# A change to a kernel

A Trainium2 kernel in raw Bass. Each change is traced through the code before it is run; then its result is given, and at the end why.

## The inputs

The reference program's inputs, by name, type and shape:

~~~text
x: float32 [6250, 256]
src: int32 [100000]
dst: int32 [100000]
edge_weight: float32 [100000]
L0_gnn_W: float32 [256, 256]
L0_gnn_b: float32 [256]
L0_mix_Wq: float32 [256, 256]
L0_mix_Wkv: float32 [512, 256]
L0_mix_Wproj: float32 [256, 256]
L0_mix_bproj: float32 [256]
L0_ffn_Wg: float32 [8, 256]
L0_ffn_bg: float32 [8]
L0_ffn_W1: float32 [8, 1024, 256]
L0_ffn_b1: float32 [8, 1024]
L0_ffn_W2: float32 [8, 256, 1024]
L0_ffn_b2: float32 [8, 256]
~~~

## The kernel

This version passes the check below. Parts that the changes do not touch are left out, as marked.

~~~python
import numpy as np
import concourse.bass as bass
from concourse import mybir
from contextlib import ExitStack
F32, F16, I32, U32, U16 = (mybir.dt.float32, mybir.dt.float16, mybir.dt.int32, mybir.dt.uint32, mybir.dt.uint16)
ALU = mybir.AluOpType
ACT = mybir.ActivationFunctionType
AX = mybir.AxisListType
P = 128
N, D = 6250, 256
NT = -(-N // P)
TAIL = N - (NT - 1) * P
NP = NT * P
E = 100000
EF = E // P
EC = EF + 1
ER = E - EF * P
ETM = (E + NT * (P - 1)) // P
UG, HG, QG = 12, 6, 4
ET = -(-ETM // (2 * UG)) * 2 * UG
W = 3
US = 17
assert EC % (2 * US) == 0
NE, H, TOP = 8, 1024, 2
MT = (TOP * N + NE * (P - 1)) // P
HB = H // P
DH = D // P
# ... lines 28 to 30 left out
MISC = 3924
CH = DH * NE * H // 1024
class Arena:
    def __init__(self, t, cols):
        self.t, self.at, self.cols = t, 0, cols
    def take(self, n, dt=F32):
        words = n if dt in (F32, I32, U32) else -(-n // 2)
        words += words % 2
        a = self.t[:, self.at:self.at + words]
        self.at += words
        assert self.at <= self.cols, (self.at, self.cols)
        return (a if dt == F32 else a.bitcast(dt))[:, 0:n]
class Core:
    pass
def matrix(a, n, m):
    return a.rearrange("p (n m) -> p n m", n=n, m=m)
# ... lines 47 to 50 left out
        self.before = self.n + self.k
# ... lines 52 to 55 left out
    def add(self, ins):
        self.k += 1
        ins.then_inc(self.sem, 1)
    def sync(self):
        self.e.wait_ge(self.sem, self.n + self.k)
    def link(self, ins):
        self.add(ins)
        self.sync()
def build(nc, A, out, stage=9):
    ctx = ExitStack()
    with ctx:
        c = Core()
        c.sem = lambda name: ctx.enter_context(nc.semaphore(name))
        sb = lambda name, n, dt=F32: ctx.enter_context(nc.sbuf_tensor(name, [P, n], dt))
        c.acc = sb("acc", NT * D)
        c.big = sb("big", 4 * 8192)
        c.rec = sb("rec", ET * W, I32)
        c.pos = sb("pos", ET, I32)
        c.misc = sb("misc", MISC)
        k = Arena(sb("consts", 424), 424)
        c.ident = k.take(P)
        c.ident16 = k.take(P, F16)
        c.before = k.take(P, F16)
        c.column = k.take(P)
        c.idx = [k.take(UG, I32) for _ in range(2)]
        c.spare = k.take(8)
        c.valid = k.take(1)
        c.scale = k.take(2)
        c.descale = k.take(2)
        ps = ctx.enter_context(nc.psum_tensor("ps", [P, 8 * 512], F32))
        c.bank = [ps[:, 512 * i:512 * i + 512] for i in range(8)]
        c.wide = [ps[:, 1024 * i:1024 * i + 1024] for i in range(4)]
        wide16 = c.big[:, :].bitcast(F16)
        c.w1 = [wide16[:, part * 16384:(part + 1) * 16384] for part in range(2)]
        c.w2 = wide16[:, 32768:65536]
        c.w2_parts = c.w2.rearrange("p (n a d) -> p n a d", a=2, d=D)
        c.acc3 = matrix(c.acc[:, :], NT, D)
        dram = lambda name, shape, dt=F32: nc.dram_tensor(name, shape, dt).ap()
        c.rec_d = dram("rec_d", (P * ET, W), I32)
# ... lines 95 to 101 stand in the diff
        if stage >= 3:
            graph(nc, c)
        if stage >= 4:
            route(nc, c, A)
            experts(nc, c, A)
            combine(nc, c, A, out)
        else:
            dump(nc, c, out, stage)
def dump(nc, c, out, stage):
    s = c.sem("dump")
    with nc.Block() as block:
        @block.sync
        def _(e):
            if stage == 1:
                e.dma_start(out[0:512, :].rearrange("(p a) d -> p (a d)", p=P)[:, 0:782], c.pos[:, 0:782].bitcast(F32)).then_inc(s, 16)
                e.wait_ge(s, 16)
            else:
                e.dma_start(out[0:(NT - 1) * P, :].rearrange("(t p) d -> p t d", p=P), c.acc3[:, 0:NT - 1, :]).then_inc(s, 16)
                e.wait_ge(s, 16)
                e.dma_start(out[(NT - 1) * P:N, :], c.acc3[0:TAIL, NT - 1, :]).then_inc(s, 16)
                e.wait_ge(s, 32)
def rank(nc, c, A):
    big, acc = Arena(c.big, 32768), Arena(c.acc, NT * D)
# ... lines 125 to 131 left out
    ones, upto, base = (acc.take(EC) for _ in range(3))
# ... lines 133 to 135 left out
    number = big.take(64)
# ... lines 137 to 145 left out
    s_load, s_out = (c.sem("rank_" + n) for n in ("load", "out"))
    s_preset, s_blank, s_k, s_hot, s_cnt, s_til, s_sta, s_end, s_row, s_base, s_pre, s_pos, s_rec, s_c, s_g, s_blkrow = (
        c.sem("rank_" + n) for n in ("preset", "blank", "consts", "hot", "counts", "tiles", "starts",
# ... lines 149 to 151 left out
    one = lambda a: a.rearrange("p (a t) -> p a t", a=1)
# ... lines 153 to 164 left out
    with nc.Block() as block:
        @block.sync
        def _(e):
            for t, a in inputs:
                e.dma_start(t[:, 0:EF], a[0:EF * P].rearrange("(p t) -> p t", p=P)).then_inc(s_load, 16)
            e.wait_ge(s_preset, 3)
            for t, a in inputs:
                e.dma_start(t[0:ER, EF:EC], a[EF * P:E].rearrange("(p t) -> p t", t=1)).then_inc(s_load, 16)
            e.wait_ge(s_blank, 2)
            e.dma_start(c.rec_d.rearrange("(p t) w -> p (t w)", p=P), blanks.rearrange("p t w -> p (t w)")).then_inc(s_out, 16)
            e.wait_ge(s_blkrow, 1)
            e.dma_start(c.blk_d, blk_row[0:1, :]).then_inc(s_out, 16)
            e.wait_ge(s_out, 32)
        @block.gpsimd
        def _(e):
            g = Chain(e, s_g)
            iota = lambda t, n: g.add(e.iota(t, pattern=[[1, n]], base=0, channel_multiplier=0,
                                             allow_small_or_imprecise_dtypes=True))
            select = lambda t, op, base, pattern, by: e.affine_select(
                out=t, in_=t, compare_op=op, fill=0.0, base=base, pattern=pattern, channel_multiplier=by).then_inc(s_k, 1)
# ... lines 185 to 202 left out
        def _(e):
            v = Chain(e, s_c)
            e.memset(src[:, EF:EC], NP + P).then_inc(s_preset, 1)
# ... lines 206 to 213 left out
            e.tensor_copy(c.ident16, c.ident).then_inc(s_k, 1)
            e.tensor_copy(c.before, before_f).then_inc(s_k, 1)
            e.tensor_scalar(pick256, pick1, 256.0, None, ALU.mult).then_inc(s_k, 1)
# ... lines 217 to 219 left out
            with e.Fori(0, NT // 7) as i:
                for u in range(7):
                    b = i * 7 + u
                    e.tensor_scalar(onehot[:, bass.ds(b, 1), :], one(blk16), number[:, bass.ds(b, 1)], None,
                                    ALU.is_equal).then_inc(s_hot, 1)
# ... lines 225 to 244 left out
            e.tensor_scalar(blk_row[0:1, :], row[0:1, 0:ET], float(D), None, ALU.mult).then_inc(s_blkrow, 1)
# ... lines 246 to 253 left out
        def _(e):
# ... lines 255 to 273 left out
            places(e, 0, 0, False)
            places(e, 1, 1, False)
            with e.Fori(1, (NT - 1) // 2) as i:
                for u in range(2):
                    places(e, i * 2 + u, u, True)
            places(e, NT - 1, 0, True)
class Step:
    def __init__(self, j, u, more=True):
        self.j, self.u, self.more, self.i = j, u, more, j * 2 + u
        self.zero = isinstance(j, int) and j == u == 0
        self.fresh = isinstance(j, int) and j == 0
# ... lines 285 to 290 stand in the diff
    assert steps % 2
    body(Step(0, 0))
    body(Step(0, 1))
    with e.Fori(1, steps // 2) as j:
        if chain:
            chain.enter(j - 1, 2 * per)
        for u in range(2):
            body(Step(j, u))
    if chain:
        chain.leave(steps // 2 - 1)
    body(Step(steps // 2, 0, False))
def carry(e, g, spare):
    g.sync()
    g.add(e.tensor_tensor(spare[:, 4:6], spare[:, 0:2], spare[:, 2:4], ALU.add))
def stats(e, v, c, st, mean, var, s_var):
# ... lines 306 to 317 left out
    e.scalar_tensor_tensor(out=var, in0=st[:, :, 0], scalar=1.0 / D, in1=var, op0=ALU.mult, op1=ALU.add).then_inc(s_var, 1)
def mix(nc, c, A):
    big, misc = Arena(c.big, 32768), Arena(c.misc, MISC)
# ... lines 321 to 328 left out
    xT = [matrix(big.take(D), DH, P) for _ in range(2)]
    low, ex = big.take(2 * D), big.take(2 * D)
# ... lines 331 to 335 left out
    bias, ones, zeros = big.take(D), big.take(P), big.take(D + 4)
    valid = c.valid
    most = big.take(6)
    most2, clamp, s_f, both = (big.take(4) for _ in range(4))
# ... lines 340 to 343 left out
    big.at = 24576
    raw = big.take(8192)
    to = [misc.take(US, I32) for _ in range(2)]
    what = [misc.take(US * W, I32) for _ in range(2)]
    spare = c.spare
    part = [misc.take(1024) for _ in range(2)]
    S = lambda name: c.sem("mix_" + name)
    s_x, s_x0, s_w, s_raw, s_red, s_v, s_g, s_std = map(S, (
        "x", "x0", "weights", "raw", "reduced", "vector", "gpsimd", "std"))
    s_sc = [S("scatter0"), S("scatter1")]
    s_xn, s_tr, s_xt, s_qk, s_vz, s_low, s_ex, s_kf, s_vo, s_zo, s_ctx = map(S, (
# ... lines 355 to 373 left out
    def norm(e, s):
        if not s.fresh:
            e.wait_ge(s_tr, s.i - 1)
        e.tensor_scalar(xn[s.u], c.acc3[:, bass.ds(s.i, 1), :], mean[:, bass.ds(s.i, 1)], rstd[:, bass.ds(s.i, 1)],
                        ALU.subtract, ALU.mult).then_inc(s_xn, 1)
    def features(e, s):
# ... lines 380 to 382 left out
        e.tensor_scalar(low, qk_ps[s.u], 0.0, None, ALU.min).then_inc(s_low, 1)
# ... lines 384 to 388 left out
        e.scalar_tensor_tensor(out=qT[:, :, bass.ds(s.i * P, P)], in0=matrix(qk_ps[s.u][:, 0:D], DH, P), scalar=0.0,
                               in1=matrix(ex[:, 0:D], DH, P), op0=ALU.max, op1=ALU.add).then_inc(s_kf, 1)
# ... lines 391 to 394 left out
    def xt_copy(e, s):
# ... lines 396 to 398 left out
        e.copy(xT[s.u], matrix(tr_ps[s.u][:, 0:D], DH, P)).then_inc(s_xt, 1)
    def copies(e, s):
        if s.more:
            xt_copy(e, s.next())
        e.wait_ge(s_low, s.i + 1)
        if not s.zero:
            e.wait_ge(s_kf, s.i)
        e.activation(ex, low, ACT.Exp).then_inc(s_ex, 1)
# ... lines 407 to 412 left out
        e.copy(vo[s.u][:, :, 0:P], matrix(vz_ps[s.u][:, 0:D], DH, P)).then_inc(s_vo, 1)
        if not s.fresh:
            e.wait_ge(s_zs[s.u], 16 * s.j)
        e.copy(zo[s.u], vz_ps[s.u][:, D:2 * D]).then_inc(s_zo, 1)
    def turn(e, s):
        e.wait_ge(s_xn, s.i + 1)
        if not s.fresh:
            e.wait_ge(s_xt, s.i - 1)
# ... lines 421 to 423 left out
    def project(e, s):
        if s.more:
            turn(e, s.next())
        e.wait_ge(s_xt, s.i + 1)
# ... lines 428 to 464 left out
    with nc.Block() as block:
        @block.sync
        def _(e):
# ... lines 468 to 482 left out
            def store(s):
                e.wait_ge(s_zo, s.i + 1)
                e.dma_start(c.z_d[bass.ds(s.i * P, P), :], zo[s.u]).then_inc(s_zs[s.u], 16)
# ... lines 486 to 489 left out
            for layer, name in enumerate(("w1T", "w2T")):
                def load(k, u):
                    e.dma_start(part[u], flat[name][:, bass.ds(k * 1024, 1024)]).then_inc(s_part[u], 16)
# ... lines 493 to 502 left out
        def _(e):
# ... lines 504 to 507 left out
            e.affine_select(out=valid, in_=valid, compare_op=ALU.is_gt, fill=0.0, base=TAIL,
                            pattern=[[0, 1]], channel_multiplier=-1).then_inc(s_k, 1)
            rec = matrix(c.rec[:, 0:EC * W], EC, W)
            def scatter(j, first, tail=False):
                for u in range(2):
                    if not first:
                        e.wait_ge(s_sc[u], 16 * US * j)
                    at = (j * 2 + u) * US
                    g.add(e.tensor_copy(to[u], c.pos[:, bass.ds(at, US)]))
                    g.add(e.tensor_copy(matrix(what[u], US, W), rec[:, bass.ds(at, US), :]))
                    carry(e, g, spare)
                    for n in range(US):
                        k = ER if tail and u == 1 and n == US - 1 else P
                        e.indirect_dma_start(out=c.rec_d, out_offset=bass.IndirectOffsetOnAxis(ap=to[u][0:k, n:n + 1], axis=0),
                                             in_=what[u][0:k, n * W:n * W + W], in_offset=None).then_inc(s_sc[u], 16)
# ... lines 523 to 532 left out
        def _(e):
# ... lines 534 to 583 left out
            e.tensor_scalar(both[0:2, 2:4], c.ident[0:2, 0:2], s_f[0:2, 1:2], None, ALU.mult).then_inc(s_mr, 1)
# ... lines 585 to 590 left out
            def low_part(layer, j, u):
                k = j * 2 + u
                e.wait_ge(s_hi, CH * layer + k + 1)
                e.scalar_tensor_tensor(out=pieces(layer, 1, k), in0=shaped(layer, part[u]), scalar=c.scale[:, layer:layer + 1],
                                       in1=pieces(layer, 0, k), op0=ALU.mult, op1=ALU.subtract).then_inc(s_lo, 1)
# ... lines 596 to 600 left out
        def _(e):
            e.wait_ge(s_var, 1)
            e.activation(std, var, ACT.Sqrt).then_inc(s_std, 1)
            xt_copy(e, Step(0, 0))
            e.wait_ge(s_k, 1)
            e.wait_ge(s_ones, 4)
            paired(e, NT, lambda s: copies(e, s))
            e.wait_ge(s_scale, 1)
            for layer in range(2):
                with e.Fori(0, CH // 2) as j:
                    for u in range(2):
                        k = j * 2 + u
                        e.wait_ge(s_part[u], 16 * (CH // 2 * layer + j + 1))
                        e.activation(pieces(layer, 0, k), shaped(layer, part[u]), ACT.Copy,
                                     scale=c.scale[:, layer:layer + 1]).then_inc(s_hi, 1)
        @block.tensor
        def _(e):
            e.wait_ge(s_w, 16 * 7)
            e.wait_ge(s_ones, 4)
            e.matmul(ctx_ps, zeros[:, 0:P], matrix(zeros[:, 0:DH * (P + 1)], DH, P + 1), start=True, stop=False)
            turn(e, Step(0, 0))
            paired(e, NT, lambda s: project(e, s))
            context_sum(e, Step(NT // 2, 0))
            e.matmul(ctx_ps, zeros[:, 0:P], matrix(zeros[:, 0:DH * (P + 1)], DH, P + 1), start=False, stop=True).then_inc(s_ctx, 1)
            e.wait_ge(s_bd, 1)
            e.wait_ge(s_zo, NT)
            attend(e, Step(0, 0))
            paired(e, NT, lambda s: out_proj(e, s))
            e.wait_ge(s_bmax, 1)
            e.transpose(c.bank[7][0:2, 0:P], most2, c.ident).then_inc(s_mt, 1)
            e.wait_ge(s_mr, 1)
            e.matmul(c.bank[7][:, 256:260], ones[0:2, :], both[0:2, :], start=True, stop=True).then_inc(s_mb, 1)
def graph(nc, c):
    misc = Arena(c.misc, MISC)
    rows = [misc.take(D) for _ in range(UG)]
# ... lines 636 to 639 left out
    S = lambda name: c.sem("graph_" + name)
    s_rec, s_near, s_idx, s_blk, s_g = map(S, ("rec", "near", "idx", "blk", "gpsimd"))
    s_row, s_mm, s_add = ([S(f"{name}{k}") for k in range(UG)] for name in ("row", "mm", "add"))
    s_hot = S("hot")
    idx, spare = c.idx, c.spare
    with nc.Block() as block:
        @block.sync
        def _(e):
            e.dma_start(c.rec[:, :], c.rec_d.rearrange("(p t) w -> p (t w)", p=P)).then_inc(s_rec, 16)
            e.dma_start(c.pos[0:1, :], c.blk_d).then_inc(s_blk, 16)
        def fetch(e, q, u):
            part = slice(u * UG, (u + 1) * UG) if isinstance(q, int) else bass.ds(q * UG, UG)
            e.copy(idx[u], rec[:, part, 0]).then_inc(s_idx, 1)
            e.copy(near[u], rec_f[:, part, 1:3]).then_inc(s_near, 1)
        @block.scalar
        def _(e):
            e.wait_ge(s_rec, 16)
            fetch(e, 0, 0)
            fetch(e, 1, 1)
            with e.Fori(1, turns // 2) as j:
                for u in range(2):
                    q = j * 2 + u
                    e.wait_ge(s_mm[UG - 1], q - 1)
                    fetch(e, q, u)
        def gather(e, g, q, u):
            for k in range(UG):
                if k % QG == 0:
                    if k == 0:
                        e.wait_ge(s_idx, q + 1)
                    if not (isinstance(q, int) and q == 0):
                        e.wait_ge(s_mm[k + QG - 1], q)
                    carry(e, g, spare)
                e.indirect_dma_start(out=rows[k], out_offset=None, in_=c.z_d,
                                     in_offset=bass.IndirectOffsetOnAxis(ap=idx[u][:, k:k + 1], axis=0)).then_inc(s_row[k], 16)
        @block.gpsimd
        def _(e):
            g = Chain(e, s_g)
            gather(e, g, 0, 0)
            gather(e, g, 1, 1)
            with e.Fori(1, turns // 2) as j:
                g.enter(j - 1, 2 * UG // QG)
                for u in range(2):
                    gather(e, g, j * 2 + u, u)
            g.leave(turns // 2 - 1)
        def one_hot(e, u, k):
            e.tensor_scalar(hot[k % HG], c.column, near[u][:, k, 0:1], near[u][:, k, 1:2],
                            ALU.is_equal, ALU.mult).then_inc(s_hot, 1)
        @block.vector
        def _(e):
# ... lines 689 to 692 left out
            def turn(q, u, more=True):
                _, starts = nc.values_load_multi_w_load_instructions(
                    c.pos[0:1, bass.ds(q * UG, UG)], engines=[mybir.EngineType.DVE], min_val=0, max_val=(NT - 1) * D)
                for k in range(UG):
# ... lines 697 to 709 left out
                    e.tensor_tensor(rows_of, rows_of, c.bank[k % HG][:, 0:D], ALU.add).then_inc(s_add[k], 1)
# ... lines 711 to 718 left out
        def _(e):
            with e.Fori(0, turns) as q:
                for k in range(UG):
                    e.wait_ge(s_hot, q * UG + k + 1)
                    e.wait_ge(s_row[k], 16 * (q + 1))
                    e.matmul(c.bank[k % HG][:, 0:D], hot[k % HG], rows[k], start=True, stop=True).then_inc(s_mm[k], 1)
def route(nc, c, A):
    misc, more, pos = Arena(c.misc, MISC), Arena(c.rec, ET * W), Arena(c.pos, ET)
    more.t = c.rec[:, :].bitcast(F32)
    pos.t = c.pos[:, :].bitcast(F32)
    c.prob = [pos.take(NT) for _ in range(TOP)]
# ... lines 730 to 735 stand in the diff
    scores = matrix(more.take(NT * NE), NT, NE)
    shared = more.at
    wg = matrix(more.take(DH * NE), DH, NE)
    bg, ones = more.take(NE), more.take(P)
    xn = [misc.take(D) for _ in range(2)]
    xT = [matrix(misc.take(D), DH, P) for _ in range(2)]
    tok = [misc.take(2 * D, F16) for _ in range(2)]
    S = lambda name: c.sem("route_" + name)
    s_w, s_v, s_var, s_std, s_ones, s_xn, s_tr, s_xt, s_gate, s_hi, s_lo = map(S, (
        "weights", "vector", "var", "std", "ones", "xn", "tr", "xt", "gate", "hi", "lo"))
    s_score = S("score")
    s_st = [S("store0"), S("store1")]
    def score(e, s):
        e.wait_ge(s_gate, s.i + 1)
        e.copy(scores[:, bass.ds(s.i, 1), :], g_ps[s.u][:, 0:NE].rearrange("p (a t) -> p a t", a=1)).then_inc(s_score, 1)
    tr_ps, g_ps = [c.bank[4], c.bank[5]], [c.bank[0], c.bank[1]]
    def norm(e, s):
# ... lines 753 to 755 left out
        e.tensor_scalar(xn[s.u], c.acc3[:, bass.ds(s.i, 1), :], mean[:, bass.ds(s.i, 1)], rstd[:, bass.ds(s.i, 1)],
                        ALU.subtract, ALU.mult).then_inc(s_xn, 1)
    def turn(e, s):
        e.wait_ge(s_xn, s.i + 1)
        if not s.fresh:
            e.wait_ge(s_xt, s.i - 1)
# ... lines 762 to 764 left out
    def gate(e, s):
        if s.more:
            turn(e, s.next())
        e.wait_ge(s_xt, s.i + 1)
# ... lines 769 to 773 left out
    with nc.Block() as block:
        @block.sync
        def _(e):
            e.dma_start(wg, A["gate_wT"]).then_inc(s_w, 16)
            e.dma_start(bg[0:1, :], A["gate_b"]).then_inc(s_w, 16)
            def store(s):
                e.wait_ge(s_lo, s.i + 1)
                e.dma_start(c.tok_d[bass.ds(s.i * P, P), :], tok[s.u]).then_inc(s_st[s.u], 16)
            paired(e, NT, store)
            e.wait_ge(s_st[0], 16 * (NT // 2 + 1))
            e.wait_ge(s_st[1], 16 * (NT // 2))
        @block.vector
        def _(e):
            v = Chain(e, s_v)
            e.memset(ones, 1.0).then_inc(s_ones, 1)
            stats(e, v, c, st, mean, var, s_var)
            e.wait_ge(s_std, 1)
            v.link(e.reciprocal(rstd, std))
            norm(e, Step(0, 0))
            def split(s):
                if s.more:
                    norm(e, s.next())
                e.wait_ge(s_hi, s.i + 1)
                e.tensor_tensor(tok[s.u][:, D:2 * D], xn[s.u], tok[s.u][:, 0:D], ALU.subtract).then_inc(s_lo, 1)
            paired(e, NT, split)
        @block.scalar
        def _(e):
            e.wait_ge(s_var, 1)
            e.activation(std, var, ACT.Sqrt).then_inc(s_std, 1)
            def copies(s):
                e.wait_ge(s_tr, s.i + 1)
                if not s.fresh:
                    e.wait_ge(s_gate, s.i - 1)
                e.copy(xT[s.u], matrix(tr_ps[s.u][:, 0:D], DH, P)).then_inc(s_xt, 1)
                if not s.fresh:
                    e.wait_ge(s_st[s.u], 16 * s.j)
                e.copy(tok[s.u][:, 0:D], xn[s.u]).then_inc(s_hi, 1)
                if not s.zero:
                    score(e, s.prev())
            paired(e, NT, copies)
            score(e, Step(NT // 2, 0))
        @block.tensor
        def _(e):
            e.wait_ge(s_w, 32)
            e.wait_ge(s_ones, 1)
            turn(e, Step(0, 0))
            paired(e, NT, lambda s: gate(e, s))
    misc.at = 0
    more.at = shared
    share = c.share
# ... lines 824 to 826 left out
    slots, after = matrix(misc.take(NE * NT), NE, NT), matrix(misc.take(NE * NT), NE, NT)
# ... lines 828 to 830 left out
    last_e, past, tiles, ends, shift = (misc.take(NE) for _ in range(5))
# ... lines 832 to 843 left out
    with nc.Block() as block:
        @block.vector
        def _(e):
# ... lines 847 to 893 left out
            v.link(e.memset(c.experts, 0))
            v.add(e.tensor_copy(c.experts[:, 1:, 0], order[:, 1:MT - 1:2]))
            v.add(e.tensor_copy(c.experts[:, :, 1], order[:, 0:MT:2]))
            v.add(e.tensor_copy(c.experts[:, 0:MT // 2, 2], order[:, 1:MT:2]))
        @block.scalar
        def _(e):
            e.wait_ge(s_gap, 1)
            e.activation(ex, gap, ACT.Exp).then_inc(s_ex, 1)
        @block.tensor
        def _(e):
            e.wait_ge(s_mask, 1)
# ... lines 905 to 912 stand in the diff
    hot_tile = [matrix(misc.take(7 * MT), 7, MT) for _ in range(2)]
    who = c.bank[2][:, 0:MT]
    s_n, s_c3, s_rows = map(S, ("number", "chain3", "rows"))
    s_used = [S("used0"), S("used1")]
# ... lines 917 to 929 stand in the diff
                v.link(e.tensor_copy(flat(tile_f[k]), part))
            def hots(g, first=False):
                some = lambda a: a[:, bass.ds(g, 1), :].rearrange("p a (t b) -> p (a t) b", b=1)
                for k in range(TOP):
                    if not first:
                        e.wait_ge(s_used[k], g)
                    v.add(e.tensor_tensor(hot_row[k], c.column.rearrange("p (a t) -> p a t", a=1).to_broadcast([P, 7, P]),
# ... lines 937 to 943 stand in the diff
                hots(g)
# ... lines 945 to 951 stand in the diff
                for k in range(TOP):
                    e.wait_ge(s_rows, g * TOP + k + 1)
                    for n in range(7):
                        l = e.matmul(who, hot_row[k][:, n, :], hot_tile[k][:, n, :], start=start and k == n == 0,
                                     stop=stop and k == TOP - 1 and n == 6)
                    l.then_inc(s_used[k], 1)
            sums(0, start=True)
            with e.Fori(1, NT // 7 - 1) as g:
                sums(g)
            sums(NT // 7 - 1, stop=True)
def experts(nc, c, A):
    misc, more = Arena(c.misc, MISC), Arena(c.rec, ET * W)
    more.t = c.rec[:, :].bitcast(F32)
    xs = [misc.take(2 * D, F16) for _ in range(2)]
    xT = [matrix(misc.take(2 * D, F16), 2 * DH, P) for _ in range(2)]
    y, y2 = ([misc.take(D) for _ in range(2)] for _ in range(2))
    bias = misc.take(H, F16)
    select = misc.take(NE * P, F16)
    more.at = NT * NE
    at_high = more.at
    high, low = ([matrix(more.take(H, F16), HB, P) for _ in range(2)] for _ in range(2))
    bias_f = more.t[:, at_high:at_high + H]
    S = lambda name: c.sem("experts_" + name)
    s_y2 = S("y2")
# ... lines 976 to 988 stand in the diff
            e.wait_ge(s_xt, s.i - 1)
# ... lines 990 to 1021 stand in the diff
            if not s.fresh and n == 0:
                e.wait_ge(s_out, s.i - 1)
            part = slice(n * half, (n + 1) * half)
            e.activation(high[s.u][:, part, :], h_ps[s.u][:, part, :], ACT.Relu).then_inc(s_high, 1)
    def result(e, s):
        e.wait_ge(s_out, s.i + 1)
        if not s.fresh:
            e.wait_ge(s_ys[s.u], 16 * s.j)
        e.activation(y2[s.u], y_ps[s.u][:, D:2 * D], ACT.Copy, scale=c.descale[:, 1:2]).then_inc(s_y2, 1)
    def total(e, s):
        e.wait_ge(s_y2, s.i + 1)
        e.scalar_tensor_tensor(out=y[s.u], in0=y_ps[s.u][:, 0:D], scalar=c.descale[:, 1:2], in1=y2[s.u],
                               op0=ALU.mult, op1=ALU.add).then_inc(s_y, 1)
    with nc.Block() as block:
        @block.sync
        def _(e):
# ... lines 1038 to 1049 stand in the diff
            e.wait_ge(s_sel, 1)
            for n, base in enumerate((0, -32)):
                e.affine_select(out=matrix(select, NE, P), in_=matrix(select, NE, P), compare_op=ALU.not_equal, fill=1.0,
                                base=base, pattern=[[-1, NE], [0, P]], channel_multiplier=1).then_inc(s_sel, 1)
                e.wait_ge(s_sel, n + 2)
            g = Chain(e, s_g)
# ... lines 1056 to 1066 stand in the diff
            e.wait_ge(s_b0, 2)
            e.activation(bias[0:NE, :], bias_f[0:NE, :], ACT.Copy, scale=c.scale[0:NE, 0:1]).then_inc(s_bh, 1)
            e.activation(bias[32:32 + NE, :], bias_f[32:32 + NE, :], ACT.Copy, scale=c.scale[32:32 + NE, 0:1]).then_inc(s_bh, 1)
            def step(s):
                e.wait_ge(s_tr, s.i + 1)
                if not s.fresh:
                    e.wait_ge(s_h, 2 * s.i - 2)
                e.copy(xT[s.u], tr_ps[s.u]).then_inc(s_xt, 1)
                if not s.zero:
                    relu(e, s.prev())
                    if not s.first2:
                        result(e, s.prev().prev())
# ... lines 1079 to 1083 left out
        def _(e):
            e.memset(bias_f, 0.0).then_inc(s_b0, 1)
            e.memset(bias, 0.0).then_inc(s_b0, 1)
            e.wait_ge(s_bh, 2)
            e.scalar_tensor_tensor(out=bias[32:32 + NE, :], in0=bias_f[32:32 + NE, :], scalar=c.scale[32:32 + NE, 0:1],
                                   in1=bias[32:32 + NE, :], op0=ALU.mult, op1=ALU.subtract).then_inc(s_bias, 1)
            def rest(s):
                for n in range(2):
                    e.wait_ge(s_high, 2 * s.i + 1 + n)
                    if not s.fresh and n == 0:
                        e.wait_ge(s_out, s.i - 1)
                    part = slice(n * half, (n + 1) * half)
                    e.scalar_tensor_tensor(out=low[s.u][:, part, :], in0=h_ps[s.u][:, part, :], scalar=0.0,
                                           in1=high[s.u][:, part, :], op0=ALU.max, op1=ALU.subtract).then_inc(s_low, 1)
# ... lines 1098 to 1100 left out
            total(e, Step(MT // 2 - 1, 1))
            total(e, Step(MT // 2, 0))
        @block.tensor
        def _(e):
            e.wait_ge(s_bias, 1)
            e.wait_ge(s_sel, 3)
            turn(e, Step(0, 0))
            known = {}
            def step(s):
                if s.u == 0:
                    _, x = nc.values_load_multi_w_load_instructions(
                        c.experts[0:1, bass.ds(s.j, 1), 0:3], engines=[mybir.EngineType.PE], min_val=0, max_val=NE - 1)
# ... lines 1113 to 1201 stand in the diff
    import numpy as _np
    import concourse.bacc as _bacc
    from concourse import mybir as _mybir
    from concourse.bass_utils import run_bass_kernel_spmd as _run
    a = {k.replace("L0_", ""): _np.asarray(v) for k, v in inputs.items()}
    rows = lambda w: w.reshape(DH, P, -1).transpose(1, 0, 2)
    lay = {"x": a["x"], "src": a["src"], "dst": a["dst"], "edge_weight": a["edge_weight"],
           "gnn_wT": rows(a["gnn_W"].T), "gnn_b": a["gnn_b"].reshape(1, D),
           "q_wT": rows(a["mix_Wq"].T), "kv_wT": rows(a["mix_Wkv"].T),
           "proj_wT": rows(a["mix_Wproj"].T), "proj_b": a["mix_bproj"].reshape(1, D),
           "gate_wT": rows(a["ffn_Wg"].T), "gate_b": a["ffn_bg"].reshape(1, NE),
           "w1T": a["ffn_W1"].transpose(2, 0, 1).reshape(DH, P, NE * H).transpose(1, 0, 2),
# ... lines 1214 to 1226 left out
~~~

## The check

Each version is built for the chip and then run in the instruction-level simulator with its race detector on. The run must end, and the outputs must be finite and agree with the reference within bounds. A version can fail by a data race, a semaphore race, a deadlock, NaN or inf, wrong values, a read of memory that it has not written, or a refusal by the build. The simulator fills memory that was never written with NaN and refuses most reads of bytes that still belong to an earlier tile.

## Change 1, to the kernel above

~~~diff
--- before.py
+++ after.py
@@ -95,7 +95,7 @@
         c.blk_d = dram("blk_d", (1, ET), I32)
         c.z_d = dram("z_d", (NP, D))
         c.tok_d = dram("tok_d", (NP, 2 * D), F16)
-        c.y_d = dram("y_d", (MT * P, D))
+        c.y_d = dram("y_d", (TOP * NP + MT * P, D))
         rank(nc, c, A)
         if stage >= 2:
             mix(nc, c, A)
@@ -285,6 +285,8 @@
         self.first2 = self.fresh
     def next(self):
         return Step(self.j + self.u, 1 - self.u)
+    def later(self, n):
+        return Step(self.j + n // 2, self.u)
     def prev(self):
         return Step(self.j - 1 + self.u, 1 - self.u)
 def paired(e, steps, body, chain=None, per=0):
@@ -730,6 +732,7 @@
     c.slot = [pos.take(NT, I32) for _ in range(TOP)]
     c.experts = matrix(pos.take((MT + 1) * 2, I32), (MT + 1) // 2, 4)
     c.token = pos.take(MT, I32)
+    c.dest = pos.take(MT, I32)
     c.share = matrix(more.take(NT * NE), NT, NE)
     st = matrix(more.take(NT * 6), NT, 6)
     mean, var, std, rstd = (more.take(NT) for _ in range(4))
@@ -905,8 +908,10 @@
             e.wait_ge(s_c, 1)
             e.matmul(flat(above), c.before, flat(mask16), start=True, stop=True)
             e.matmul(flat(sums), ones16, flat(mask16), start=True, stop=True).then_inc(s_cnt, 1)
-    misc.at = 0
-    number = misc.take(NT)
+    misc.at, more.at = 0, shared
+    number = [misc.take(NT) for _ in range(TOP)]
+    nowhere = more.take(MT)
+    empty, row_of = more.take(MT), more.take(MT)
     row_f, tile_f = ([matrix(misc.take(NT), NT // 7, 7) for _ in range(TOP)] for _ in range(2))
     part = misc.take(NT, I32)
     hot_row = [matrix(misc.take(7 * P), 7, P) for _ in range(2)]
@@ -917,13 +922,17 @@
     with nc.Block() as block:
         @block.gpsimd
         def _(e):
-            e.iota(number, pattern=[[P, NT]], base=0, channel_multiplier=1, allow_small_or_imprecise_dtypes=True).then_inc(s_n, 1)
+            for k in range(TOP):
+                e.iota(number[k], pattern=[[TOP * P, NT]], base=k + 1, channel_multiplier=TOP,
+                       allow_small_or_imprecise_dtypes=True).then_inc(s_n, 1)
+            e.iota(nowhere, pattern=[[P, MT]], base=TOP * NP, channel_multiplier=1,
+                   allow_small_or_imprecise_dtypes=True).then_inc(s_n, 1)
         @block.vector
         def _(e):
             v = Chain(e, s_c3)
-            e.wait_ge(s_n, 1)
-            v.link(e.tensor_tensor(number[:, NT - 1:NT], number[:, NT - 1:NT], c.valid, ALU.mult))
+            e.wait_ge(s_n, TOP + 1)
             for k in range(TOP):
+                v.add(e.tensor_tensor(number[k][:, NT - 1:NT], number[k][:, NT - 1:NT], c.valid, ALU.mult))
                 v.link(e.tensor_scalar(part, c.slot[k], P - 1, None, ALU.bitwise_and))
                 v.link(e.tensor_copy(flat(row_f[k]), part))
                 v.link(e.tensor_scalar(part, c.slot[k], 7, None, ALU.logical_shift_right))
@@ -937,7 +946,7 @@
                                           some(row_f[k]).to_broadcast([P, 7, P]), ALU.is_equal))
                     v.link(e.tensor_tensor(hot_tile[k], c.column[:, 0:MT].rearrange("p (a t) -> p a t", a=1).to_broadcast([P, 7, MT]),
                                            some(tile_f[k]).to_broadcast([P, 7, MT]), ALU.is_equal))
-                    e.tensor_tensor(hot_tile[k], hot_tile[k], some(matrix(number, NT // 7, 7)).to_broadcast([P, 7, MT]), ALU.mult).then_inc(s_rows, 1)
+                    e.tensor_tensor(hot_tile[k], hot_tile[k], some(matrix(number[k], NT // 7, 7)).to_broadcast([P, 7, MT]), ALU.mult).then_inc(s_rows, 1)
             hots(0, True)
             with e.Fori(1, NT // 7) as g:
                 v.enter(g - 1, 2 * TOP)
@@ -945,7 +954,14 @@
             v.leave(NT // 7 - 1)
             for k in range(TOP):
                 e.wait_ge(s_used[k], NT // 7)
-            e.tensor_copy(c.token, who)
+            v.add(e.tensor_scalar(empty, who, 0.0, None, ALU.is_equal))
+            v.sync()
+            v.add(e.tensor_tensor(nowhere, empty, nowhere, ALU.mult))
+            v.link(e.scalar_tensor_tensor(out=row_of, in0=who, scalar=-1.0, in1=empty, op0=ALU.add, op1=ALU.add))
+            v.link(e.tensor_copy(c.dest, row_of))
+            v.add(e.tensor_scalar(c.token, c.dest, TOP // 2, None, ALU.logical_shift_right))
+            v.link(e.tensor_tensor(row_of, row_of, nowhere, ALU.add))
+            v.link(e.tensor_copy(c.dest, row_of))
         @block.tensor
         def _(e):
             def sums(g, start=False, stop=False):
@@ -976,13 +992,15 @@
     s_b, s_b0, s_bh, s_bias, s_sel, s_tr, s_xt, s_h, s_high, s_low, s_y, s_out = map(S, (
         "b1", "b1_0", "b1_high", "bias", "select", "tr", "xt", "h", "high", "low", "y", "out"))
     s_g = S("gpsimd")
-    at = [misc.take(1, I32) for _ in range(2)]
+    at, to = ([misc.take(1, I32) for _ in range(2)] for _ in range(2))
+    AHEAD = 4
     s_xs, s_ys = [S("xs0"), S("xs1")], [S("ystore0"), S("ystore1")]
     tr_ps = [matrix(c.bank[u][:, 0:D].bitcast(F16), 2 * DH, P) for u in range(2)]
     h_ps = [matrix(c.wide[1 + u], HB, P) for u in range(2)]
     y_ps = [c.bank[6], c.bank[7]]
     half = HB // 2
     w1h, w1l = c.w1
+    BEHIND = ((), (), (0,), (1,), (2,), (3, 4), (5,), (6, 7))
     def turn(e, s):
         e.wait_ge(s_xs[s.u], 16 * (s.j + 1))
         if not s.fresh:
@@ -990,32 +1008,33 @@
         for n in range(2 * DH):
             l = e.transpose(tr_ps[s.u][:, n, :], xs[s.u][:, n * P:n * P + P], c.ident16)
         l.then_inc(s_tr, 1)
-    def first(e, s, x):
-        e.wait_ge(s_xt, s.i + 1)
-        for m in range(HB):
-            if not s.fresh and m % half == 0:
-                e.wait_ge(s_low, 2 * s.i - 3 + m // half)
-            o = h_ps[s.u][:, m, :]
-            e.matmul(o, bias[:, m * P:m * P + P], select[:, bass.ds(x * P, P)], start=True, stop=False)
-            for h in range(DH):
-                at = bass.ds(x * H + (h * NE * H + m * P), P)
-                e.matmul(o, w1h[:, at], xT[s.u][:, h, :], start=False, stop=False)
-                e.matmul(o, w1h[:, at], xT[s.u][:, DH + h, :], start=False, stop=False)
-                l = e.matmul(o, w1l[:, at], xT[s.u][:, h, :], start=False, stop=h == DH - 1)
-            if m % half == half - 1:
-                l.then_inc(s_h, 1)
-    def second(e, s, x):
-        e.wait_ge(s_low, 2 * s.i + 2)
-        if not s.fresh:
+    def first(e, s, x, m):
+        if m == 0:
+            e.wait_ge(s_xt, s.i + 1)
+        if not s.fresh and m % half == 0:
+            e.wait_ge(s_low, 2 * s.i - 3 + m // half)
+        o = h_ps[s.u][:, m, :]
+        e.matmul(o, bias[:, m * P:m * P + P], select[:, bass.ds(x * P, P)], start=True, stop=False)
+        for h in range(DH):
+            at = bass.ds(x * H + (h * NE * H + m * P), P)
+            e.matmul(o, w1h[:, at], xT[s.u][:, h, :], start=False, stop=False)
+            e.matmul(o, w1h[:, at], xT[s.u][:, DH + h, :], start=False, stop=False)
+            l = e.matmul(o, w1l[:, at], xT[s.u][:, h, :], start=False, stop=h == DH - 1)
+        if m % half == half - 1:
+            l.then_inc(s_h, 1)
+    def second(e, s, x, m):
+        if m % half == 0:
+            e.wait_ge(s_low, 2 * s.i + 1 + m // half)
+        if m == 0 and not s.fresh:
             e.wait_ge(s_y, s.i - 1)
-        for m in range(HB):
-            at = x * (2 * D) + m * NE * 2 * D
-            if m == HB - 1:
-                e.matmul(y_ps[s.u][:, 0:D], low[s.u][:, m, :], c.w2[:, bass.ds(at, D)], start=False, stop=False)
-            l = e.matmul(y_ps[s.u], high[s.u][:, m, :], c.w2[:, bass.ds(at, 2 * D)], start=m == 0, stop=m == HB - 1)
-            if m < HB - 1:
-                e.matmul(y_ps[s.u][:, 0:D], low[s.u][:, m, :], c.w2[:, bass.ds(at, D)], start=False, stop=False)
-        l.then_inc(s_out, 1)
+        at = x * (2 * D) + m * NE * 2 * D
+        if m == HB - 1:
+            e.matmul(y_ps[s.u][:, 0:D], low[s.u][:, m, :], c.w2[:, bass.ds(at, D)], start=False, stop=False)
+        l = e.matmul(y_ps[s.u], high[s.u][:, m, :], c.w2[:, bass.ds(at, 2 * D)], start=m == 0, stop=m == HB - 1)
+        if m < HB - 1:
+            e.matmul(y_ps[s.u][:, 0:D], low[s.u][:, m, :], c.w2[:, bass.ds(at, D)], start=False, stop=False)
+        else:
+            l.then_inc(s_out, 1)
     def relu(e, s):
         for n in range(2):
             e.wait_ge(s_h, 2 * s.i + 1 + n)
@@ -1038,12 +1057,6 @@
             e.wait_ge(s_b0, 1)
             e.dma_start(bias_f[0:NE, :], A["b1"]).then_inc(s_b, 16)
             e.dma_start(bias_f[32:32 + NE, :], A["b1"]).then_inc(s_b, 16)
-            def store(s):
-                e.wait_ge(s_y, s.i + 1)
-                e.dma_start(c.y_d[bass.ds(s.i * P, P), :], y[s.u]).then_inc(s_ys[s.u], 16)
-            paired(e, MT, store)
-            e.wait_ge(s_ys[0], 16 * (MT // 2 + 1))
-            e.wait_ge(s_ys[1], 16 * (MT // 2))
         @block.gpsimd
         def _(e):
             e.memset(select, 0.0).then_inc(s_sel, 1)
@@ -1056,11 +1069,29 @@
             def gather(s):
                 if not s.fresh:
                     e.wait_ge(s_tr, s.i - 1)
-                g.add(e.tensor_copy(at[s.u], c.token[:, bass.ds(s.i, 1)]))
+                column = bass.ds(s.i, 1) if not isinstance(s.i, int) else slice(s.i, s.i + 1)
+                g.add(e.tensor_copy(at[s.u], c.token[:, column]))
                 carry(e, g, c.spare)
                 e.indirect_dma_start(out=xs[s.u], out_offset=None, in_=c.tok_d,
                                      in_offset=bass.IndirectOffsetOnAxis(ap=at[s.u][:, 0:1], axis=0)).then_inc(s_xs[s.u], 16)
-            paired(e, MT, gather, g, 2)
+            def scatter(s):
+                e.wait_ge(s_y, s.i + 1)
+                if not s.fresh:
+                    e.wait_ge(s_ys[s.u], 16 * s.j)
+                g.add(e.tensor_copy(to[s.u], c.dest[:, bass.ds(s.i, 1)]))
+                carry(e, g, c.spare)
+                e.indirect_dma_start(out=c.y_d, out_offset=bass.IndirectOffsetOnAxis(ap=to[s.u][:, 0:1], axis=0),
+                                     in_=y[s.u], in_offset=None).then_inc(s_ys[s.u], 16)
+            def both(s):
+                scatter(s)
+                gather(s.later(AHEAD))
+            for i in range(AHEAD):
+                gather(Step(i // 2, i % 2))
+            paired(e, MT - AHEAD, both, g, 4)
+            for i in range(MT - AHEAD, MT):
+                scatter(Step(i // 2, i % 2))
+            e.wait_ge(s_ys[0], 16 * (MT // 2 + 1))
+            e.wait_ge(s_ys[1], 16 * (MT // 2))
         @block.scalar
         def _(e):
             e.wait_ge(s_b, 32)
@@ -1113,89 +1144,112 @@
                     known[-1], known[0], known[1] = x
                 if s.more:
                     turn(e, s.next())
-                first(e, s, known[s.u])
-                if not s.zero:
-                    second(e, s.prev(), known[s.u - 1])
+                for m in range(HB):
+                    first(e, s, known[s.u], m)
+                    if not s.zero:
+                        for n in BEHIND[m]:
+                            second(e, s.prev(), known[s.u - 1], n)
             paired(e, MT, step)
-            second(e, Step(MT // 2, 0), known[0])
+            for m in range(HB):
+                second(e, Step(MT // 2, 0), known[0], m)
 def combine(nc, c, A, out):
-    misc = Arena(c.misc, MISC)
-    ys = [[misc.take(D) for _ in range(TOP)] for _ in range(2)]
-    o, first = ([misc.take(D) for _ in range(2)] for _ in range(2))
-    at = [misc.take(TOP, I32) for _ in range(2)]
-    b2 = misc.take(D)
-    cb = [misc.take(NE) for _ in range(2)]
+    G = 7
+    steps = NT // G
+    big, misc = Arena(c.big, 4 * 8192), Arena(c.misc, MISC)
+    ys = [big.take(G * TOP * D).rearrange("p (t k d) -> p t k d", t=G, k=TOP) for _ in range(2)]
+    b2 = matrix(big.take(G * D), G, D)
+    cb = [misc.take(P) for _ in range(2)]
     cbT = [misc.take(P) for _ in range(2)]
+    pairs = -(-G // 2)
     S = lambda name: c.sem("combine_" + name)
-    s_b2, s_cb, s_ct, s_cbT, s_b = map(S, ("b2", "cb", "ct", "cbT", "b"))
-    ct_ps, b_ps = [c.bank[2], c.bank[3]], [c.bank[6], c.bank[7]]
-    s_g, s_v, s_o = map(S, ("gpsimd", "vector", "o"))
-    s_y, s_st = [S("y0"), S("y1")], [S("store0"), S("store1")]
-    one = lambda a: a.rearrange("p (a d) -> p a d", a=1)
+    s_b2, s_z, s_cb, s_ct, s_cbT, s_b, s_v, s_read, s_o, s_st = map(S, (
+        "b2", "zero", "cb", "ct", "cbT", "b", "vector", "read", "o", "store"))
+    s_y = [S("y0"), S("y1")]
+    b_ps = [matrix(c.bank[m], 2, D) for m in range(pairs)]
+    ct_ps = [c.bank[pairs], c.bank[pairs + 1]]
+    tiles = lambda s, n, k: bass.ds(s.i * G + n, k)
     with nc.Block() as block:
-        @block.gpsimd
-        def _(e):
-            g = Chain(e, s_g)
-            def gather(s):
+        @block.sync
+        def _(e):
+            def load(s):
                 if not s.fresh:
                     e.wait_ge(s_o, s.i - 1)
-                for k in range(TOP):
-                    g.add(e.tensor_copy(at[s.u][:, k:k + 1], c.slot[k][:, bass.ds(s.i, 1)]))
-                carry(e, g, c.spare)
-                for k in range(TOP):
-                    e.indirect_dma_start(out=ys[s.u][k], out_offset=None, in_=c.y_d,
-                                         in_offset=bass.IndirectOffsetOnAxis(ap=at[s.u][:, k:k + 1], axis=0)).then_inc(s_y[s.u], 16)
-            paired(e, NT, gather, g, 3)
-        @block.vector
-        def _(e):
-            v = Chain(e, s_v)
-            def add(s):
-                e.wait_ge(s_b, s.i + 1)
-                v.link(e.tensor_tensor(one(first[s.u]), one(b_ps[s.u][:, 0:D]), c.acc3[:, bass.ds(s.i, 1), :], ALU.add))
-                e.wait_ge(s_y[s.u], 16 * TOP * (s.j + 1))
-                v.link(e.scalar_tensor_tensor(out=first[s.u], in0=ys[s.u][0], scalar=c.prob[0][:, bass.ds(s.i, 1)],
-                                              in1=first[s.u], op0=ALU.mult, op1=ALU.add))
-                if not s.fresh:
-                    e.wait_ge(s_st[s.u], 16 * s.j)
-                e.scalar_tensor_tensor(out=o[s.u], in0=ys[s.u][1], scalar=c.prob[1][:, bass.ds(s.i, 1)],
-                                       in1=first[s.u], op0=ALU.mult, op1=ALU.add).then_inc(s_o, 1)
-            paired(e, NT, add, v, 2)
+                full = G if s.more else G - 1
+                for n, size, to in ((s.i * G * P, full * P, ys[s.u][:, 0:full]), (N - TAIL, TAIL, ys[s.u][0:TAIL, G - 1:G])):
+                    if size:
+                        e.dma_start(to.rearrange("p t k d -> p t (k d)"),
+                                    c.y_d[bass.ds(TOP * n, TOP * size), :].rearrange(
+                                        "(t p k) d -> p t (k d)", p=min(P, size), k=TOP)).then_inc(s_y[s.u], 16)
+                    if s.more:
+                        break
+            paired(e, steps, load)
         @block.scalar
         def _(e):
-            def copies(s):
+            def shares(s):
                 if not s.fresh:
                     e.wait_ge(s_ct, s.i - 1)
-                e.copy(cb[s.u].rearrange("p (a n) -> p a n", a=1), c.share[:, bass.ds(s.i, 1), :]).then_inc(s_cb, 1)
+                e.copy(matrix(cb[s.u][:, 0:G * NE], G, NE), c.share[:, tiles(s, 0, G), :]).then_inc(s_cb, 1)
                 if not s.fresh:
-                    e.wait_ge(s_b, s.i - 1)
+                    e.wait_ge(s_b, pairs * (s.i - 1))
                 e.wait_ge(s_ct, s.i + 1)
-                e.copy(cbT[s.u][0:NE, :], ct_ps[s.u][0:NE, 0:P]).then_inc(s_cbT, 1)
-            paired(e, NT, copies)
+                e.copy(cbT[s.u], ct_ps[s.u][:, 0:P]).then_inc(s_cbT, 1)
+            e.wait_ge(s_z, 3)
+            for t in range(G):
+                e.dma_start(b2[t * NE:t * NE + NE, t, :], A["b2"]).then_inc(s_b2, 16)
+            paired(e, steps, shares)
+        @block.gpsimd
+        def _(e):
+            with e.Fori(0, steps - 1) as i:
+                e.wait_ge(s_o, i + 1)
+                e.dma_start(out[bass.ds(i * (G * P), G * P), :].rearrange("(t p) d -> p t d", p=P),
+                            c.acc3[:, bass.ds(i * G, G), :]).then_inc(s_st, 16)
+            e.wait_ge(s_o, steps)
+            e.dma_start(out[N - TAIL - (G - 1) * P:N - TAIL, :].rearrange("(t p) d -> p t d", p=P),
+                        c.acc3[:, NT - G:NT - 1, :]).then_inc(s_st, 16)
+            e.dma_start(out[N - TAIL:N, :], c.acc3[0:TAIL, NT - 1, :]).then_inc(s_st, 16)
+            e.wait_ge(s_st, 16 * (steps + 1))
+        @block.vector
+        def _(e):
+            v = Chain(e, s_v)
+            for t in (cb[0], cb[1], b2):
+                e.memset(t, 0.0).then_inc(s_z, 1)
+            def add(s):
+                for m in range(pairs):
+                    e.wait_ge(s_b, pairs * s.i + m + 1)
+                    k = min(2, G - 2 * m)
+                    a = c.acc3[:, tiles(s, 2 * m, k), :]
+                    l = e.tensor_tensor(a, b_ps[m][:, 0:k, :], a, ALU.add).then_inc(s_read, 1)
+                e.wait_ge(s_read, pairs * s.i + pairs)
+                e.wait_ge(s_y[s.u], 16 * (s.j + (1 if s.more else 2)))
+                for k in range(TOP):
+                    for n in range(G):
+                        t = tiles(s, n, 1)
+                        a = c.acc3[:, t, :]
+                        l = e.scalar_tensor_tensor(out=a, in0=ys[s.u][:, n:n + 1, k, :], scalar=c.prob[k][:, t], in1=a,
+                                                   op0=ALU.mult, op1=ALU.add)
+                        if k < TOP - 1:
+                            v.add(l)
+                        elif n == G - 1:
+                            l.then_inc(s_o, 1)
+                    if k < TOP - 1:
+                        v.sync()
+            paired(e, steps, add, v, G)
         @block.tensor
         def _(e):
-            e.wait_ge(s_b2, 16)
+            e.wait_ge(s_b2, 16 * G)
             def bias(s):
                 e.wait_ge(s_cb, s.i + 1)
                 if not s.fresh:
                     e.wait_ge(s_cbT, s.i - 1)
-                e.transpose(ct_ps[s.u][0:NE, 0:P], cb[s.u], c.ident).then_inc(s_ct, 1)
+                e.transpose(ct_ps[s.u][:, 0:P], cb[s.u], c.ident).then_inc(s_ct, 1)
                 e.wait_ge(s_cbT, s.i + 1)
-                if not s.fresh:
-                    e.wait_ge(s_o, s.i - 1)
-                e.matmul(b_ps[s.u][:, 0:D], cbT[s.u][0:NE, :], b2[0:NE, :], start=True, stop=True).then_inc(s_b, 1)
-            paired(e, NT, bias)
-        @block.sync
-        def _(e):
-            e.dma_start(b2[0:NE, :], A["b2"]).then_inc(s_b2, 16)
-            def store(s):
-                e.wait_ge(s_o, s.i + 1)
-                if s.more:
-                    e.dma_start(out[bass.ds(s.i * P, P), :], o[s.u]).then_inc(s_st[s.u], 16)
-                else:
-                    e.dma_start(out[N - TAIL:N, :], o[s.u][0:TAIL, :]).then_inc(s_st[s.u], 16)
-            paired(e, NT, store)
-            e.wait_ge(s_st[0], 16 * (NT // 2 + 1))
-            e.wait_ge(s_st[1], 16 * (NT // 2))
+                for n in range(G):
+                    if n % 2 == 0 and not s.zero:
+                        e.wait_ge(s_read, pairs * (s.i - 1) + n // 2 + 1)
+                    l = e.matmul(b_ps[n // 2][:, n % 2, :], cbT[s.u], b2[:, n, :], start=True, stop=True)
+                    if n % 2 or n == G - 1:
+                        l.then_inc(s_b, 1)
+            paired(e, steps, bias)
 _INS = ["x", "src", "dst", "edge_weight", "gnn_wT", "gnn_b", "q_wT", "kv_wT", "proj_wT", "proj_b",
         "gate_wT", "gate_b", "w1T", "b1", "w2T", "b2"]
 def kernel(**inputs):
~~~

### Trace

**1. The diff in order.**
- `y_d` grows to 2·6272 + 105·128 = 25984 rows.
- `later(n)` gives a Step n ahead.
- `c.dest` is added in the `pos` arena.
- Route's third block gets two `number` tiles, `nowhere`, `empty`, `row_of`, a count of 3 on `s_n`, and a computed `c.dest`.
- Experts gets `to`, `AHEAD`, `BEHIND`, and `first`/`second` called per m. Sync's linear store is replaced by an indirect scatter on gpsimd.
- The tensor step interleaves `second(prev)` into `first`.
- Combine is rewritten: seven tiles per step, linear loads, block-diagonal `b2`, banks 0 to 5, in-place `acc3`, stores from gpsimd.

**2. Space.** NT=49, TAIL=106, NP=6272, MT=105, ET=840. In `pos`: 100 + 100 + 212 + 106 + 106 = 624 words of 840. In `more`, share 392, st 294, four of 50 and scores 392 give 1278, if the printed takes are all that precede `shared`. Three of 106 make 1596 of 2520. In `misc`: 100 + 200 + 50 + 1792 + 2·736 = 3614 words of 3924, so 310 words (1240 bytes) remain. Experts' printed takes end at 3080 words. Combine's `big` uses 8960 of 32768. All fit.

**3. Route numbers.** `base=k + 1`, `[[TOP * P, NT]]`, `channel_multiplier=TOP` give 2·token + k + 1. The first is 1 and the last is 12544 for k=1, exact in fp32. Three iotas meet `wait_ge(s_n, TOP + 1)`. The tail column is multiplied by `c.valid`, and the following `v.link` covers that add before `hots` reads it. Token 0 with k=0 now reads 1, so it is distinct from an empty slot.

**4. Is the in-place tail of route ordered?** `empty` is followed by `v.sync()`. `nowhere` and `row_of` are both covered by the next link. A full slot gives who−1 = 2·token + k; an empty one gives 0−1+1 = 0. `c.token` is `c.dest` shifted right by 1, so it is the token, or 0 when empty. The second write of `c.dest` could overtake the shift's read, but `v.link(e.tensor_tensor(row_of, row_of, nowhere, ALU.add))` counts the shift before it waits. Empty slots become 12544 + 128m + p, at most 25983, inside 25984 rows. Only one input of each instruction is in PSUM. `v.enter(g - 1, 2 * TOP)` still matches four chained instructions per trip.

**5. Scatter destinations.** Each valid (token, k) owns one slot, and empties get distinct rows past 12543. The Trainium skill's DMA page says that repeated indices within one scatter lose writes; none repeat here. Rows 12500 to 12543 stay unwritten, which matters for step 11.

**6. Gpsimd loop counts.** Gathers 0 to 3 come first. Gather 2 waits `s_tr` ≥ 1 and gather 3 waits ≥ 2. Then `paired(e, MT - AHEAD, ...)` has 101 steps, which is odd. Trip 0 scatters 0 and gathers 4 (`s_tr` ≥ 3); the middle trip at i=50 gathers 54; the last, i=100, gathers 104 through `slice`. Scatters 101 to 104 follow. Each body chains four instructions, matching `g, 4`. For i=101 (j=50, u=1) the wait is 800, and scatters 1 to 99 supply 50 increments. The closing waits 16·53 and 16·52 match. `to[u]`, `at[u]` and `y[u]` are rewritten only after `s_ys[u]`, `s_tr`, and `s_ys` through `result`, respectively.

**7. Can scatter and gather on one queue deadlock?** Scalar writes `y2` for i in step i+2, after `s_tr` ≥ i+3. Vector's loop is partly left out, but its two closing totals, 103 and 104, show that totals run two steps behind. At worst total(i) follows rest(i+2), which needs relu(i+2) in scalar step i+3, hence turn(i+3) and gather(i+3). Before scatter(i), gathers through i+3 have been issued. For i=0, gather 3 needs only turns 0 and 1, and turn(1) opens tensor step 0. AHEAD=4 covers the longest dependence exactly.

**8. Interleaved matmuls.** `BEHIND` covers 0 to 7 once each. In tensor step i, `second(i-1, 0)` comes after m=2 and waits `s_low` ≥ 2i−1; `second(i-1, 4)` waits ≥ 2i. Both need relu(i−1), whose `s_h` values came in step i−1, and scalar step i, whose `s_tr` ≥ i+1 came from turn(i) there. Neither needs `first(i)` to finish. The wait `s_y` ≥ i−2 asks for total(i−3), reachable by step 7. The open group in bank 6 or 7 is interleaved with groups in banks 2 to 5, so no `start` clears its bits. `high[u]` is still guarded by `s_out` ≥ i−1. The last pass, on `Step(52, 0)`, uses `known[0]`.

**9. Combine bias path.** Three memsets precede scalar's `wait_ge(s_z, 3)`, and seven DMAs fill diagonal blocks before `wait_ge(s_b2, 16 * G)`. `cb` columns 56 to 127 stay zero, so the full 128-square transpose reads written data. `cbT` row 8t+e times `b2[:, n, :]` keeps only t=n. `cbT[u]` is rewritten after `s_b` ≥ 4(i−1), when step i−2 is done, and `ct_ps[u]` after `s_cbT` ≥ i−1.

**10. PSUM banks 0 to 3.** Does a second `start=True` in one bank spoil the first half? The skill's PSUM page says that it clears bits, not data, and nothing accumulates here. Vector reads bank m only after `s_b` ≥ 4i+m+1, raised by the pair's last matmul. PE rewrites it after `s_read` ≥ 4(i−1)+n/2+1; for step 1, bank 0, that is 1. No engine pair shares a bank unordered.

**11. Loads.** Steps 0 to 5 load 1792 rows each as t=7, p=128, k=2, and row 2·token+k matches `c.dest`. Step 6 loads tokens 5376 to 6143 and then 6144 to 6249 into `ys[0][0:106, 6:7]`. Row 12500 is never read. Partitions 106 to 127 of that slice hold step 4's values, which are written and whose results are never stored. `s_y[0]` ends at 3+2 increments, and the wait is 16·(3+2) = 80. `load` waits `s_o` ≥ i−1 before reusing a buffer.

**12. In-place `acc3`.** The four PSUM adds are covered by `s_read` ≥ 4i+4. Seven chained k=0 updates are followed by `v.sync()`, so k=1 does not read stale data; per=G matches. Only the seventh k=1 update increments `s_o`. Could gpsimd's store pass the other six? The skill's TensorE page calls DVE strict FIFO and its PSUM page says that engine-attached updates fire on completion, so the seventh completing comes after the rest. This is the narrowest ordering in the block.

**13. Stores.** Six loop stores, then 5376:6144 from tiles 42 to 47, then 106 rows, make eight increments; `16 * (steps + 1)` is 128. Destinations are disjoint, and later vector updates touch other tiles. `s_st` is waited on only at its full value. Combine still makes twelve semaphores.

**14. Weighing.** No fault was found. The riskiest new access is gpsimd's read of `acc3` after one increment per seven updates, closed by `l.then_inc(s_o, 1)` on the last in-order instruction. Next comes the scatter/gather order, closed by `AHEAD = 4`. Some doubt stays for the unseen vector loop and for how the builder treats the new dynamic access patterns. The forecast is that the version passes.

Verdict before the run: it passes the check (chance of passing: 80 in 100).

### Result

The version passed the check.

## Why change 1 passed

A near version failed with a semaphore race:

~~~text
SemaphoreRace: Activation (I-6765) increments semaphore 253:combine_store from 96 to 112 and is not ordered after Pool (I-7338)'s wait for it >= 96, which can be met by Pool (I-6792) (incremented it to 16), Pool (I-6792) (incremented it to 32), Pool (I-6792) (incremented it to 48), Pool (I-6792) (incremented it to 64), Pool (I-6792) (incremented it to 80), Pool (I-6792) (incremented it to 96) and also by Pool (I-6792) (incremented it to 32), Pool (I-6792) (incremented it to 48), Pool (I-6792) (incremented it to 64), Pool (I-6792) (incremented it to 80), Pool (I-6792) (incremented it to 96) and this update: on hardware the wait may pass after either.
~~~

From that version to this one (the hunks that bear on the fault; 2 others are left out):

~~~diff
--- before.py
+++ after.py
@@ -1189,13 +1189,19 @@
                 if not s.fresh:
                     e.wait_ge(s_ct, s.i - 1)
-                e.copy(matrix(cb[s.u], G, NE), c.share[:, tiles(s, 0, G), :]).then_inc(s_cb, 1)
+                e.copy(matrix(cb[s.u][:, 0:G * NE], G, NE), c.share[:, tiles(s, 0, G), :]).then_inc(s_cb, 1)
                 if not s.fresh:
                     e.wait_ge(s_b, pairs * (s.i - 1))
                 e.wait_ge(s_ct, s.i + 1)
-                e.copy(cbT[s.u][0:rows, :], ct_ps[s.u][0:rows, 0:P]).then_inc(s_cbT, 1)
-            e.wait_ge(s_z, 1)
+                e.copy(cbT[s.u], ct_ps[s.u][:, 0:P]).then_inc(s_cbT, 1)
+            e.wait_ge(s_z, 3)
             for t in range(G):
                 e.dma_start(b2[t * NE:t * NE + NE, t, :], A["b2"]).then_inc(s_b2, 16)
             paired(e, steps, shares)
+        @block.gpsimd
+        def _(e):
+            with e.Fori(0, steps - 1) as i:
+                e.wait_ge(s_o, i + 1)
+                e.dma_start(out[bass.ds(i * (G * P), G * P), :].rearrange("(t p) d -> p t d", p=P),
+                            c.acc3[:, bass.ds(i * G, G), :]).then_inc(s_st, 16)
             e.wait_ge(s_o, steps)
             e.dma_start(out[N - TAIL - (G - 1) * P:N - TAIL, :].rearrange("(t p) d -> p t d", p=P),
@@ -1203,14 +1209,9 @@
             e.dma_start(out[N - TAIL:N, :], c.acc3[0:TAIL, NT - 1, :]).then_inc(s_st, 16)
             e.wait_ge(s_st, 16 * (steps + 1))
-        @block.gpsimd
-        def _(e):
-            with e.Fori(0, steps - 1) as i:
-                e.wait_ge(s_o, i + 1)
-                e.dma_start(out[bass.ds(i * (G * P), G * P), :].rearrange("(t p) d -> p t d", p=P),
-                            c.acc3[:, bass.ds(i * G, G), :]).then_inc(s_st, 16)
         @block.vector
         def _(e):
             v = Chain(e, s_v)
-            e.memset(b2, 0.0).then_inc(s_z, 1)
+            for t in (cb[0], cb[1], b2):
+                e.memset(t, 0.0).then_inc(s_z, 1)
             def add(s):
                 for m in range(pairs):
~~~

The place most easily broken is the count on `s_st`. In this version all eight output stores are issued by gpsimd: six in the `Fori`, then two after `e.wait_ge(s_o, steps)`. All raise one semaphore. The printed final wait, `16 * (steps + 1)` = 128, needs every one of them.

In the near version the loop was on gpsimd, while the two tail stores and the 128 wait were on scalar. Its only gate, `s_o` ≥ 7, orders scalar behind the vector updates, not behind Pool's stores. The message shows the result: Activation's update from 96 to 112 is not ordered after Pool's wait for ≥ 96. That wait can be met by six Pool increments, or by five and Activation's. No printed line makes a Pool wait at 96; likely the builder adds it at the loop's or block's end. With the tail behind the loop on gpsimd, such a wait at the loop's end comes before the tail stores are issued, and one at the block's end would have to count all eight stores.

The deciding rule comes from the message: different sets of increments must not be able to meet one wait. The DMA page supports it: completion is not FIFO, and DMAs sharing a semaphore can satisfy a partial count early. The widened `cb`, transpose and `s_z` edits concern other accesses; whether the narrower forms would have failed alone is not run.

On a chip. No chip run of this version is shown, and a pass in the simulator leaves that open.

The trace in hindsight. Step 13 comes nearest: it counts 6 + 2 = 8 increments and a full wait of 128. It does not say that a single queue issues all eight, which is what separates this version from its neighbour, so the real risk was closed only in part. Step 14 ranked the single `s_o` increment and `AHEAD = 4` as riskier instead. Step 7 rests partly on the left-out vector loop, which it infers from the two closing `total` calls. Step 2 says openly that it assumes no unseen takes before `shared`. The pass settles, for the simulator, the open doubts about that vector loop and about the dynamic access patterns.

To carry over. When stores that raise one semaphore are divided between engines, list every issuer and every wait, possible builder waits included, and check at least that no partial count can be met by another queue's completion; issuing all of them from one queue, as here, removes the other queue.
